# Edge scan with per-tile list building software-pipelined into the next tile, fewer semaphores, activation-table warm-ups and nested gather conditions

A Trainium2 kernel in raw Bass, reviewed for correctness before it was run.

## The reference

~~~python
import numpy as np
import jax
import jax.numpy as jnp
def _softmax(x, axis=-1):
    return jax.nn.softmax(x, axis=axis)
def _gelu(x):
    return jax.nn.gelu(x, approximate=True)
def _silu(x):
    return jax.nn.silu(x)
def _sigmoid(x):
    return jax.nn.sigmoid(x)
def _layernorm(x, axis=-1, eps=1e-05):
    m = jnp.mean(x, axis=axis, keepdims=True)
    v = jnp.var(x, axis=axis, keepdims=True)
    return (x - m) / jnp.sqrt(v + eps)
def _scatter_add(tgt, idx, src, axis=0):
    return tgt.at[idx].add(src)
def _segment_sum(src, seg, n):
    return jax.ops.segment_sum(src, seg, n)
kernel_name = 'mk_adj_preln_d2_adj_r2_d2f1ac'
def setup_inputs(seed: int=0):
    np.random.seed(seed)
    _w = jnp.asarray
    def _rec_inputs():
        import jax
        import jax.numpy as jnp
        _gk = jax.random.key(seed)
        x = -0.000929 + 1 * jax.random.normal(jax.random.fold_in(_gk, 1), (8192, 128), jnp.float32)
        _a = jax.random.bernoulli(jax.random.fold_in(_gk, 2), 0.000976562, (8192, 8192))
        adj = _a.astype(jnp.int32)
        return (x, adj)
    x, adj = _rec_inputs()
    def _L0_gnn_setup():
        import jax, jax.numpy as jnp
        import numpy as np
        N = 4096
        D_IN = 128
        D_OUT = 128
        ALPHA = 0.2
        NEG = -9000000000000000.0
        key = jax.random.key(seed)
        k1, k2, k3, k4 = jax.random.split(key, 4)
        input = jax.random.normal(k1, (N, D_IN), dtype=jnp.float32)
        adj = jax.random.randint(k2, (N, N), 0, 2, dtype=jnp.int32)
        lim_w = 1.414 * np.sqrt(6.0 / (D_IN + D_OUT))
        W = jax.random.uniform(k3, (D_IN, D_OUT), jnp.float32, -lim_w, lim_w)
        lim_a = 1.414 * np.sqrt(6.0 / (2 * D_OUT + 1))
        a = jax.random.uniform(k4, (2 * D_OUT, 1), jnp.float32, -lim_a, lim_a)
        return {'input': input, 'adj': adj, 'W': W, 'a': a}
    _L0_gnn_all = _L0_gnn_setup()
    _L0_gnn_in = {k: v for k, v in _L0_gnn_all.items() if k in ('W', 'a')}
    del _L0_gnn_all
    def _L1_gnn_setup():
        import jax, jax.numpy as jnp
        import numpy as np
        N = 4096
        IN_F = 128
        OUT_F = 128
        ALPHA = 0.2
        NEG_INF = -9000000000000000.0
        key = jax.random.key(seed)
        k1, k2, k3, k4 = jax.random.split(key, 4)
        h = jax.random.normal(k1, (N, IN_F), dtype=jnp.float32)
        adj = jax.random.randint(k2, (N, N), 0, 2, dtype=jnp.int32)
        W = jax.random.normal(k3, (IN_F, OUT_F), dtype=jnp.float32) * (1.0 / np.sqrt(IN_F))
        limit = 1.414 * np.sqrt(6.0 / (2 * OUT_F + 1))
        a = jax.random.uniform(k4, (2 * OUT_F, 1), dtype=jnp.float32, minval=-limit, maxval=limit)
        return {'h': h, 'adj': adj, 'W': W, 'a': a}
    _L1_gnn_all = _L1_gnn_setup()
    _L1_gnn_in = {k: v for k, v in _L1_gnn_all.items() if k in ('W', 'a')}
    del _L1_gnn_all
    return {'x': x, 'adj': adj, 'L0_gnn_W': _L0_gnn_in['W'], 'L0_gnn_a': _L0_gnn_in['a'], 'L1_gnn_W': _L1_gnn_in['W'], 'L1_gnn_a': _L1_gnn_in['a']}
def reference(x, adj, L0_gnn_W, L0_gnn_a, L1_gnn_W, L1_gnn_a):
    import jax
    import jax.numpy as jnp
    def _L0_gnn_ref(input, adj, W, a):
        import jax, jax.numpy as jnp
        import numpy as np
        N = 4096
        D_IN = 128
        D_OUT = 128
        ALPHA = 0.2
        NEG = -9000000000000000.0
        h = input @ W
        a1 = a[:D_OUT, 0]
        a2 = a[D_OUT:, 0]
        e = (h @ a1)[:, None] + (h @ a2)[None, :]
        e = jnp.where(e > 0, e, ALPHA * e)
        e = jnp.where(adj > 0, e, NEG)
        attention = jax.nn.softmax(e, axis=1)
        h_prime = attention @ h
        return jax.nn.elu(h_prime)
    def _L1_gnn_ref(h, adj, W, a):
        import jax, jax.numpy as jnp
        import numpy as np
        N = 4096
        IN_F = 128
        OUT_F = 128
        ALPHA = 0.2
        NEG_INF = -9000000000000000.0
        Wh = h @ W
        a1 = a[:OUT_F, 0]
        a2 = a[OUT_F:, 0]
        s1 = Wh @ a1
        s2 = Wh @ a2
        e = jax.nn.leaky_relu(s1[:, None] + s2[None, :], negative_slope=ALPHA)
        masked = jnp.where(adj > 0, e, NEG_INF)
        attention = jax.nn.softmax(masked, axis=1)
        h_prime = attention @ Wh
        return jax.nn.elu(h_prime)
    h = jnp.maximum(_layernorm(x, axis=-1), 0.0)
    x = x + _L0_gnn_ref(h, adj, L0_gnn_W, L0_gnn_a)
    h = jnp.maximum(_layernorm(x, axis=-1), 0.0)
    x = x + _L1_gnn_ref(h, adj, L1_gnn_W, L1_gnn_a)
    return x
_drawn_inputs = setup_inputs
def setup_inputs(seed=0):
    import zlib
    import numpy as np
    out = dict(_drawn_inputs(seed))
    spreads = {}
    factors = {}
    for name, (base, spread) in spreads.items():
        noise = np.random.default_rng([zlib.crc32(name.encode()), seed]).standard_normal(out[name].shape)
        drawn = base * np.exp(spread * noise) if base else spread * noise
        out[name] = jnp.asarray(drawn.astype(out[name].dtype))
    for name, factor in factors.items():
        out[name] = (out[name] * factor).astype(out[name].dtype)
    return out
~~~

## The kernel before

This version passed the check below.

Parts that the change does not touch are left out, as marked.

~~~python
from contextlib import ExitStack, contextmanager
import concourse.bass as bass
from concourse import mybir
P = 128
ALPHA = 0.2
NEG = -9000000000000000.0
EPS = 1e-5
ALU = mybir.AluOpType
ACT = mybir.ActivationFunctionType
F32 = mybir.dt.float32
BF16 = mybir.dt.bfloat16
I32 = mybir.dt.int32
U32 = mybir.dt.uint32
AX_X = mybir.AxisListType.X
D = 128
S2, S1 = D, D + 1
AUG = D + 2
ONE = D + 2
ROW = D + 4
CAND = 8
SLOTS = 32
DEG, OWN = SLOTS, SLOTS + 1
REC = SLOTS + 4
LOW = 256
def weights_stage(nc, const, W_dram, a_dram):
    L = len(W_dram)
    ident, waug = const["ident"], const["waug"]
    with ExitStack() as ctx:
        w_t = ctx.enter_context(nc.sbuf_tensor("w_t", [P, L, D], F32))
        a21 = ctx.enter_context(nc.sbuf_tensor("a21", [P, L, 2], F32))
        ps_t = ctx.enter_context(nc.psum_tensor("ps_wt", [P, L, D], F32))
        ps_a = ctx.enter_context(nc.psum_tensor("ps_wa", [P, L, 2], F32))
# ... lines 33 to 46 left out
        @block.gpsimd
        def _(pool):
            nc.gpsimd.memset(ident[:], 0.0).then_inc(blank, 1)
            pool.wait_ge(blank, 1)
            nc.gpsimd.affine_select(out=ident[:], in_=ident[:], compare_op=ALU.not_equal, fill=1.0,
                                    base=0, pattern=[[-1, P]], channel_multiplier=1).then_inc(drawn, 1)
        @block.tensor
        def _(pe):
            pe.wait_ge(loaded, 48 * L)
            pe.wait_ge(drawn, 1)
            for l in range(L):
                nc.tensor.transpose(ps_t[:, l, :], waug[:, l, 0:D], ident[:]).then_inc(turned, 1)
            pe.wait_ge(kept, 1)
            for l in range(L):
                nc.tensor.matmul(ps_a[:, l, :], w_t[:, l, :], a21[:, l, :], start=True, stop=True).then_inc(scored, 1)
        @block.vector
        def _(dve):
            nc.vector.memset(const["eps"][:], EPS).then_inc(done, 1)
            dve.wait_ge(turned, L)
            nc.vector.tensor_copy(w_t[:], ps_t[:]).then_inc(kept, 1)
            dve.wait_ge(scored, L)
            nc.vector.tensor_copy(waug[:, :, S2:AUG], ps_a[:]).then_inc(done, 1)
def signal(nc, const, name):
    const["signals"].append(nc.alloc_semaphore(name))
# ... lines 71 to 78 left out
def node_transform(nc, const, layer, x_dram, table, self_rows, s2_line, only_if=None):
    N = x_dram.shape[0]
    tag = "" if only_if is None else "again"
    Q = 4
    STEPS = N // (Q * P)
# ... lines 84 to 88 left out
    with ExitStack() as ctx:
        def sb(name, shape):
            return ctx.enter_context(nc.sbuf_tensor(f"{name}{tag}{layer}", shape, F32))
# ... lines 92 to 104 left out
        ps_h = [ctx.enter_context(nc.psum_tensor(f"ps_h{b}_{tag}{layer}", [P, Q, P], F32)) for b in range(2)]
        ps_w = [ctx.enter_context(nc.psum_tensor(f"ps_w{b}_{tag}{layer}", [P, Q, 256], F32)) for b in range(2)]
        summed = sem("h_summed")
        widened = sem("h_widened")
        averaged = sem("averaged")
        mean_ready = sem("mean_ready")
        line = sb("line", [1, 2, Q * P])
        ps_l = [ctx.enter_context(nc.psum_tensor(f"ps_l{b}_{tag}{layer}", [P, Q * P], F32)) for b in range(2)]
        x_loaded = [sem(f"x_loaded{b}_") for b in range(2)]
        x_padded = sem("x_padded")
        x_hat_free = sem("x_hat_free")
        stat = sem("stat")
        aggr = sem("aggr")
        rooted = sem("rooted")
        inverted = sem("inverted")
        normed = sem("normed")
        turned = sem("turned")
        relued = sem("relued")
        multiplied = sem("multiplied")
        row_ready = sem("row_ready")
# ... lines 125 to 128 left out
        def _(sp):
            with when(sp, only_if):
                with sp.Fori(0, STEPS // 2) as i:
                    for b in range(2):
                        sp.wait_ge(x_padded, 1)
                        sp.wait_ge(stored[b], 48 * i + 48)
                        sp.dma_start(x_in[:, b, :, 0:D], x_v[bass.ds(2 * i + b, 1)].rearrange("o p q d -> (o p) q d")).then_inc(x_loaded[b], 16)
        @block.vector
        def _(dve):
            with when(dve, only_if):
# ... lines 139 to 160 left out
                dve.wait_ge(relued, STEPS)
                nc.vector.reduce_sum(h_sum[:], h_sums[:], AX_X).then_inc(summed, 1)
                dve.wait_ge(summed, 1)
                nc.vector.tensor_copy(h_sum_wide[:], h_sum[:].to_broadcast([P, P])).then_inc(widened, 1)
                dve.wait_ge(averaged, 1)
                nc.vector.tensor_scalar(mean_wh[:], ps_l[0][:, 0:D], 1.0 / N, None, ALU.mult).then_inc(mean_ready, 1)
        @block.scalar
        def _(act):
            with when(act, only_if):
                act.wait_ge(padded, 2)
                act.sem_inc(x_hat_free, 2)
                for b in range(2):
                    act.sem_inc(stored[b], 48)
                with act.Fori(0, STEPS // 2) as i:
                    for b in range(2):
                        s = 2 * i + b
                        act.wait_ge(aggr, Q * s + Q)
                        nc.scalar.activation(std[:, b, :], mv[:, b, :, 1], ACT.Sqrt, bias=eps[:, 0:1]).then_inc(rooted, 1)
                        act.wait_ge(turned, s + 1)
                        nc.scalar.activation(h_t[:, b], ps_h[b][:], ACT.Relu,
                                             accum_out=h_sums[:, bass.ds(s, 1)]).then_inc(relued, 1)
                        act.sem_inc(x_hat_free, 1)
                        act.wait_ge(multiplied, s + 1)
                        act.wait_ge(stored[b], 48 * i + 48)
                        nc.scalar.activation(rows[:, b, :, 0:AUG], ps_w[b][:, :, 0:AUG], ACT.Copy).then_inc(row_ready, 1)
                        nc.scalar.activation(x_in[:, b, :, D:D + 1], ps_w[b][:, :, S1:S1 + 1], ACT.Copy).then_inc(row_ready, 1)
                        nc.scalar.activation(line[:, b], ps_l[b][0:1, :], ACT.Copy).then_inc(row_ready, 1)
                        act.wait_ge(row_ready, 3 * s + 3)
                        act.dma_start(t_v[bass.ds(s, 1)].rearrange("o p q d -> (o p) q d"), rows[:, b]).then_inc(stored[b], 16)
                        act.dma_start(self_v[bass.ds(s, 1)].rearrange("o p q d -> (o p) q d"), x_in[:, b]).then_inc(stored[b], 16)
                        act.dma_start(s2_line[:, bass.ds(s * (Q * P), Q * P)], line[:, b]).then_inc(stored[b], 16)
                for b in range(2):
                    act.wait_ge(stored[b], 48 * (STEPS // 2 + 1))
        @block.tensor
        def _(pe):
            with when(pe, only_if):
                with pe.Fori(0, STEPS // 2) as i:
                    for b in range(2):
                        s = 2 * i + b
                        pe.wait_ge(normed, s + 1)
                        for q in range(Q):
                            op = nc.tensor.transpose(ps_h[b][:, q, :], x_hat[:, b, q, :], ident[:])
                        op.then_inc(turned, 1)
                        pe.wait_ge(relued, s + 1)
                        for q in range(Q):
                            op = nc.tensor.matmul(ps_w[b][:, q, 0:AUG], h_t[:, b, q, :], waug[:, layer, :], start=True, stop=True)
                        op = nc.tensor.matmul(ps_l[b][0:1, :], waug[:, layer, S2:S2 + 1], h_t[:, b].rearrange("p q n -> p (q n)"),
                                              start=True, stop=True)
                        op.then_inc(multiplied, 1)
                pe.wait_ge(widened, 1)
                pe.wait_ge(row_ready, 3 * STEPS)
                nc.tensor.matmul(ps_l[0][:, 0:D], h_sum_wide[:], waug[:, layer, 0:D], start=True, stop=True).then_inc(averaged, 1)
def dense_attention(nc, const, layer, table, s2_line, adj, x_dram, dst, only_if=None):
    N = x_dram.shape[0]
    NB = N // P
    CW = 2048
    NCH = N // CW
    EW = 512
    NE = N // EW
    KQ = EW // P
    BIG = -2.0 * NEG
# ... lines 222 to 226 left out
    with ExitStack() as ctx:
        def sb(name, shape, dt=F32):
            return ctx.enter_context(nc.sbuf_tensor(f"{name}{layer}", shape, dt))
# ... lines 230 to 247 left out
        ps_t = [ctx.enter_context(nc.psum_tensor(f"d_pst{b}_{layer}", [P, KQ, P], F32)) for b in range(2)]
        ps_o = ctx.enter_context(nc.psum_tensor(f"d_pso_{layer}", [P, ONE + 1], F32))
# ... lines 250 to 267 left out
        C_STEP = 4 * NCH
        @block.sync
        def _(sp):
            with when(sp, only_if):
                sp.dma_start(wh[:], t_v).then_inc(resident, 16)
                sp.dma_start(s2b[:], s2_line.to_broadcast([P, N])).then_inc(resident, 16)
                with sp.Fori(0, NB) as t:
# ... lines 275 to 280 left out
                    sp.dma_start(dst_v[bass.ds(t, 1)].rearrange("o p d -> (o p) d"), fin[:]).then_inc(stored, 16)
                sp.wait_ge(stored, 16 * NB + 16)
        @block.vector
        def _(dve):
            with when(dve, only_if):
# ... lines 286 to 289 left out
                with dve.Fori(0, NB) as t:
                    dve.wait_ge(e_free, t + 1)
                    for c in range(NCH):
                        ec = e[:, c * CW:(c + 1) * CW]
                        nc.vector.tensor_scalar(ec, s2b[:, c * CW:(c + 1) * CW], wh[:, bass.ds(t, 1), S1], None, ALU.add).then_inc(step, 1)
                        dve.wait_ge(step, C_STEP * t + 4 * c + 1)
                        nc.vector.scalar_tensor_tensor(ec, ec, ALPHA, ec, ALU.mult, ALU.max).then_inc(step, 1)
                        dve.wait_ge(adj_loaded[c], 16 * t + 16)
                        nc.vector.tensor_scalar(pen[:], adj_in[:, c, :], 0, BIG, ALU.is_gt, ALU.mult).then_inc(step, 1)
                        dve.wait_ge(step, C_STEP * t + 4 * c + 3)
                        dve.sem_inc(adj_free, 1)
                        nc.vector.scalar_tensor_tensor(ec, pen[:], NEG, ec, ALU.add, ALU.min).then_inc(step, 1)
                        dve.wait_ge(step, C_STEP * t + 4 * c + 4)
                        op = nc.vector.reduce_max(mx[:, c:c + 1], ec, AX_X)
                        op.then_inc(maxed, 1)
                    dve.wait_ge(maxed, (NCH + 1) * t + NCH)
                    nc.vector.tensor_reduce(neg_max[:], mx[:], AX_X, ALU.max, negate=True).then_inc(maxed, 1)
                    for c in range(NE):
                        dve.wait_ge(turned, NE * t + c + 1)
# ... lines 309 to 311 left out
                    dve.wait_ge(o_step, 2 * t + 1)
                    nc.vector.tensor_scalar(o[:], ps_o[:, 0:D], rden[:, 0:1], None, ALU.mult).then_inc(o_step, 1)
                    dve.wait_ge(o_step, 2 * t + 2)
                    nc.vector.tensor_scalar(low[:], o[:], 0.0, None, ALU.min).then_inc(low_ready, 1)
                    dve.wait_ge(x_loaded, 16 * t + 16)
                    nc.vector.scalar_tensor_tensor(res[:], o[:], 0.0, x_in[:], ALU.max, ALU.add).then_inc(x_free, 1)
                    dve.wait_ge(x_free, t + 2)
                    dve.wait_ge(ex_ready, t + 1)
                    dve.wait_ge(stored, 16 * t + 16)
                    nc.vector.scalar_tensor_tensor(fin[:], ex[:], -1.0, res[:], ALU.add, ALU.add).then_inc(fin_ready, 1)
        @block.scalar
        def _(act):
            with when(act, only_if):
                act.sem_inc(e_free, 1)
                with act.Fori(0, NB) as t:
                    act.wait_ge(maxed, (NCH + 1) * t + NCH + 1)
                    for c in range(NE):
                        act.wait_ge(turned, NE * t + c + 1 - 2) if c >= 2 else None
                        nc.scalar.activation(p_row[:, c % 2, :], e[:, c * EW:(c + 1) * EW], ACT.Exp,
                                             bias=neg_max[:, 0:1]).then_inc(exped, 1)
                    act.wait_ge(exped, NE * t + NE)
                    act.sem_inc(e_free, 1)
                    act.wait_ge(low_ready, t + 1)
                    nc.scalar.activation(ex[:], low[:], ACT.Exp).then_inc(ex_ready, 1)
        @block.tensor
        def _(pe):
            with when(pe, only_if):
                pe.wait_ge(resident, 32)
                def product(t, c):
                    pe.wait_ge(kept, NE * t + c + 1)
                    for q in range(KQ):
                        op = nc.tensor.matmul(ps_o[:], p_t[:, c % 2, q, :], wh[:, KQ * c + q, 0:ONE + 1],
# ... lines 344 to 346 left out
                with pe.Fori(0, NB) as t:
                    for c in range(NE):
                        pe.wait_ge(exped, NE * t + c + 1)
                        for q in range(KQ):
                            op = nc.tensor.transpose(ps_t[c % 2][:, q, :], p_row[:, c % 2, q * P:(q + 1) * P], ident[:])
# ... lines 352 to 355 left out
def scan_edges(nc, const, adj, keys, crowded):
    N = adj.shape[0]
    NT = N // P
    CW = 2048
    NCH = N // CW
    BW = 512
    NB = CW // BW
    adj_v = adj.rearrange("(t p) (c w) -> t c p w", p=P, w=CW)
    with ExitStack() as ctx:
        def sb(name, shape, dt=F32):
            return ctx.enter_context(nc.sbuf_tensor(name, shape, dt))
        def sem(name):
            return signal(nc, const, name)
        adj_in = sb("s_adj", [P, NCH, CW], I32)
        edge = sb("s_edge", [P, 2, CW], BF16)
        lift = sb("s_lift", [P, P], BF16)
        ones2 = sb("s_ones2", [2, P], BF16)
        col = sb("s_col", [2, N], BF16)
        col_high = sb("s_col_high", [1, N], BF16)
        cand = sb("s_cand", [P, N // BW, CAND])
        rest = sb("s_rest", [P, 2, N // BW * CAND])
        top = sb("s_top", [P, SLOTS])
        ps = [ctx.enter_context(nc.psum_tensor(f"s_ps{b}", [P, NB, BW], F32)) for b in range(2)]
        adj_loaded = [sem(f"s_adj_loaded{c}") for c in range(NCH)]
        adj_free = sem("s_adj_free")
        edge_ready = sem("s_edge_ready")
        edge_free = sem("s_edge_free")
        lifted = sem("s_lifted")
        numbered = sem("s_numbered")
        col_ready = sem("s_col_ready")
        keyed = sem("s_keyed")
        key_free = sem("s_key_free")
        picked = sem("s_picked")
        top_ready = sem("s_top_ready")
        top_free = sem("s_top_free")
        block = ctx.enter_context(nc.Block())
        @block.sync
        def _(sp):
            sp.wait_ge(numbered, 2)
            sp.dma_start(col[1:2, :], col_high[:]).then_inc(col_ready, 16)
            with sp.Fori(0, NT) as t:
                for c in range(NCH):
                    sp.wait_ge(adj_free, NCH * t + c + 1)
                    sp.dma_start(adj_in[:, c, :], adj_v[bass.ds(t, 1), c].rearrange("o p w -> (o p) w")).then_inc(adj_loaded[c], 16)
        @block.gpsimd
        def _(pool):
            nc.gpsimd.memset(lift[:], 0.0).then_inc(lifted, 1)
            pool.wait_ge(lifted, 1)
            nc.gpsimd.affine_select(out=lift[:], in_=lift[:], compare_op=ALU.not_equal, fill=float(N),
                                    base=0, pattern=[[-1, P]], channel_multiplier=1).then_inc(lifted, 1)
            nc.gpsimd.memset(ones2[:], 1.0).then_inc(lifted, 1)
            nc.gpsimd.iota(col[0:1, :], [[0, N // LOW], [1, LOW]], base=0, channel_multiplier=0,
                           allow_small_or_imprecise_dtypes=True).then_inc(numbered, 1)
            nc.gpsimd.iota(col_high[:], [[LOW, N // LOW], [0, LOW]], base=0, channel_multiplier=0,
                           allow_small_or_imprecise_dtypes=True).then_inc(numbered, 1)
        @block.scalar
        def _(act):
            act.sem_inc(adj_free, NCH)
            with act.Fori(0, NT) as t:
                for c in range(NCH):
                    act.wait_ge(adj_loaded[c], 16 * t + 16)
                    act.wait_ge(edge_free, NCH * t + c + 1)
                    nc.scalar.activation(edge[:, c % 2, :], adj_in[:, c, :], ACT.Sign).then_inc(edge_ready, 1)
                    if c >= 1:
                        act.wait_ge(edge_ready, NCH * t + c)
                        act.sem_inc(adj_free, 1)
                act.wait_ge(edge_ready, NCH * t + NCH)
                act.sem_inc(adj_free, 1)
                act.wait_ge(top_ready, t + 1)
                nc.scalar.activation(keys[:, bass.ds(t, 1), :].rearrange("p o k -> p (o k)"), top[:], ACT.Copy).then_inc(top_free, 1)
        @block.tensor
        def _(pe):
            pe.sem_inc(edge_free, 2)
            pe.wait_ge(lifted, 3)
            pe.wait_ge(col_ready, 16)
            with pe.Fori(0, NT) as t:
                for c in range(NCH):
                    pe.wait_ge(key_free, NCH * t + c + 1)
                    for w in range(NB):
                        nc.tensor.matmul(ps[c % 2][:, w, :], ones2[:], col[:, (c * NB + w) * BW:(c * NB + w + 1) * BW],
                                         start=True, stop=False)
                    pe.wait_ge(edge_ready, NCH * t + c + 1)
                    for w in range(NB):
                        op = nc.tensor.matmul(ps[c % 2][:, w, :], lift[:], edge[:, c % 2, w * BW:(w + 1) * BW],
                                              start=False, stop=True)
                    op.then_inc(keyed, 1)
                    pe.wait_ge(keyed, NCH * t + c + 1)
                    pe.sem_inc(edge_free, 1)
        @block.vector
        def _(dve):
            dve.sem_inc(key_free, 2)
            dve.sem_inc(top_free, 1)
            ROUNDS = SLOTS // CAND
            MARKS = NCH + 2 * ROUNDS
            def settled(value):
                dve.wait_ge(picked, value)
                dve.nop(nofuse=True)
            with dve.Fori(0, NT) as t:
                for c in range(NCH):
                    dve.wait_ge(keyed, NCH * t + c + 1)
                    dve.nop(nofuse=True)
                    for w in range(NB):
                        op = nc.vector.max(cand[:, c * NB + w, :], ps[c % 2][:, w, :])
                    op.then_inc(picked, 1)
                    if c >= 1:
                        settled(MARKS * t + c)
                        dve.sem_inc(key_free, 1)
                settled(MARKS * t + NCH)
                dve.sem_inc(key_free, 1)
                nc.vector.reduce_max(crowded[:, bass.ds(t, 1)], cand[:, :, CAND - 1], AX_X).then_inc(picked, 1)
                dve.wait_ge(top_free, t + 1)
                dve.nop(nofuse=True)
                left = cand[:].rearrange("p b k -> p (b k)")
                for r in range(ROUNDS):
                    best = top[:, r * CAND:(r + 1) * CAND]
                    nc.vector.max(best, left).then_inc(picked, 1)
                    if r < ROUNDS - 1:
                        settled(MARKS * t + NCH + 2 * r + 2)
                        nc.vector.match_replace(rest[:, r % 2, :], best, left, imm_value=-2.0 * N).then_inc(picked, 1)
                        settled(MARKS * t + NCH + 2 * r + 3)
                        left = rest[:, r % 2, :]
                dve.wait_ge(picked, MARKS * t + NCH + 2 * ROUNDS)
                dve.sem_inc(top_ready, 1)
def order_rows(nc, const, keys, crowded, records, gathers_of, overflow):
    NT = keys.shape[1]
    N = NT * P
    FAR = float(1 << 20)
    BANK = 512
    with ExitStack() as ctx:
        def sb(name, shape, dt=F32):
            return ctx.enter_context(nc.sbuf_tensor(name, shape, dt))
        def sem(name):
            return signal(nc, const, name)
        valid = sb("o_valid", [P, NT, SLOTS])
        far = sb("o_far", [P, NT, SLOTS])
        degree = sb("o_degree", [P, NT])
# ... lines 492 to 504 left out
        ps_u = ctx.enter_context(nc.psum_tensor("o_ps_u", [P, SLOTS * NT], F32))
        ps_t = ctx.enter_context(nc.psum_tensor("o_ps_t", [P, SLOTS * NT], F32))
# ... lines 507 to 517 left out
        @block.gpsimd
        def _(pool):
            nc.gpsimd.memset(rec[:], 0).then_inc(blank, 1)
            nc.gpsimd.memset(ones_bf[:], 1.0).then_inc(blank, 1)
            nc.gpsimd.memset(one[:], 1.0).then_inc(blank, 1)
            pool.wait_ge(blank, 3)
            nc.gpsimd.affine_select(out=after[:], in_=ones_bf[:], compare_op=ALU.is_ge, fill=0.0,
                                    base=0, pattern=[[-1, P]], channel_multiplier=1).then_inc(drawn, 1)
            nc.gpsimd.iota(falling[:], [[-1, SLOTS]], base=SLOTS - 1, channel_multiplier=0,
                           allow_small_or_imprecise_dtypes=True).then_inc(drawn, 1)
            nc.gpsimd.iota(const["slot"][:], [[1, SLOTS]], base=0, channel_multiplier=0,
                           allow_small_or_imprecise_dtypes=True).then_inc(drawn, 1)
            nc.gpsimd.iota(rec[:, :, OWN:OWN + 1], [[P, NT]], base=0, channel_multiplier=1).then_inc(drawn, 1)
            pool.wait_ge(ranked, 1)
            pool.wait_ge(drawn, 4)
            for t in range(NT):
                pool.indirect_dma_start(records, bass.IndirectOffsetOnAxis(ap=rank_i[:, t:t + 1], axis=0),
                                        rec[:, t, :], None, bounds_check=N - 1, oob_is_err=False).then_inc(scattered, 16)
            pool.wait_ge(scattered, 16 * NT)
            pool.dma_start(head[:].rearrange("o (t a) -> o t a", a=1),
                           records.bitcast(F32).rearrange("(t p) r -> p t r", p=P)[0:1, :, DEG:DEG + 1],
                           allow_slow_non_contiguous=True).then_inc(head_loaded, 16)
        @block.tensor
        def _(pe):
            pe.wait_ge(member_ready, 1)
            pe.wait_ge(drawn, 1)
            flat = member[:].rearrange("p c t -> p (c t)")
            for b in range(0, SLOTS * NT, BANK):
# ... lines 546 to 550 left out
            op.then_inc(counted, 1)
            pe.wait_ge(most_ready, 1)
            nc.tensor.matmul(ps_t[0:1, 0:1], most[:, 3:4], one[:], start=True, stop=True).then_inc(most_summed, 1)
        @block.vector
        def _(dve):
            chain = [0]
            def link(op):
                chain[0] += 1
                op.then_inc(step, 1)
                dve.wait_ge(step, chain[0])
            link(nc.vector.tensor_scalar(valid[:], keys[:], float(N), None, ALU.is_ge))
            link(nc.vector.reduce_sum(degree[:], valid[:], AX_X))
            link(nc.vector.tensor_scalar(bounded[:], degree[:], float(SLOTS - 1), None, ALU.min))
            dve.wait_ge(drawn, 4)
            nc.vector.tensor_tensor(member[:], falling[:].unsqueeze(2).to_broadcast([P, SLOTS, NT]),
                                    bounded[:].unsqueeze(1).to_broadcast([P, SLOTS, NT]), ALU.is_equal).then_inc(member_ready, 1)
            link(nc.vector.scalar_tensor_tensor(far[:], valid[:], -FAR, keys[:], ALU.mult, ALU.add))
            link(nc.vector.tensor_scalar(rec[:, :, 0:SLOTS], far[:], FAR - N, None, ALU.add))
            link(nc.vector.tensor_copy(rec[:].bitcast(F32)[:, :, DEG], degree[:]))
            link(nc.vector.reduce_max(most[:, 0:1], crowded[:], AX_X))
            link(nc.vector.reduce_max(most[:, 1:2], degree[:], AX_X))
            link(nc.vector.tensor_scalar(most[:, 2:3], most[:, 0:1], float(N), None, ALU.is_ge))
            link(nc.vector.tensor_scalar(most[:, 3:4], most[:, 1:2], float(SLOTS), most[:, 2:3], ALU.is_ge, ALU.max))
            dve.wait_ge(counted, 1)
            link(nc.vector.tensor_tensor_scan(upto[:], one[:].to_broadcast([P, SLOTS * NT]), ps_t[:], 0.0, ALU.mult, ALU.add))
            dve.sem_inc(most_ready, 1)
            link(nc.vector.tensor_tensor(upto[:], upto[:], ps_u[:], ALU.subtract))
            link(nc.vector.tensor_tensor(upto[:], upto[:], member[:].rearrange("p c t -> p (c t)"), ALU.mult))
            link(nc.vector.reduce_sum(rank[:], upto[:].rearrange("p (c t) -> p t c", t=NT), AX_X))
# ... lines 580 to 590 left out
def sparse_attention(nc, const, layer, table, self_rows, records, gathers_of, dst):
    N = table.shape[0]
    NT = N // P
    BIG = -2.0 * NEG
# ... lines 595 to 597 left out
    with ExitStack() as ctx:
        def sb(name, shape, dt=F32):
            return ctx.enter_context(nc.sbuf_tensor(f"{name}{layer}", shape, dt))
# ... lines 601 to 621 left out
        rec_loaded = [sem(f"a_rec_loaded{b}_") for b in range(2)]
        rec_free = sem("a_rec_free")
        near_free = sem("a_near_free")
        gathered = [sem(f"a_gathered{b}_") for b in range(2)]
        scattered = [sem(f"a_scattered{b}_") for b in range(2)]
        out_free = sem("a_out_free")
        cleared = sem("a_cleared")
        step = sem("a_step")
        weighed = sem("a_weighed")
        summed = sem("a_summed")
        max_ready = sem("a_max_ready")
        exp_ready = sem("a_exp_ready")
        low_ready = sem("a_low_ready")
        ex_ready = sem("a_ex_ready")
        fin_ready = sem("a_fin_ready")
        block = ctx.enter_context(nc.Block())
        @block.sync
        def _(sp):
            with sp.Fori(0, NT // 2) as i:
                for b in range(2):
                    sp.wait_ge(rec_free, 2 * i + b + 1)
                    sp.dma_start(rec[:, b, :], rec_v[bass.ds(2 * i + b, 1)].rearrange("o p r -> (o p) r")).then_inc(rec_loaded[b], 16)
        @block.gpsimd
        def _(pool):
            for b in range(2):
                nc.gpsimd.memset(near[b][:], 0.0).then_inc(cleared, 1)
            pool.wait_ge(cleared, 2)
            pool.sem_inc(near_free, 2)
            pool.sem_inc(out_free, 2)
            def gather(t, turn, b):
                index = rec[:, b, :].bitcast(U32)
                count = pool.value_load(gathers_of[0:1, bass.ds(t, 1), 0], min_val=0, max_val=SLOTS)
                pool.wait_ge(rec_loaded[b], 16 * turn + 16)
                pool.nop(nofuse=True)
                pool.wait_ge(near_free, t + 1)
                pool.nop(nofuse=True)
                def one(out, src, k):
                    pool.indirect_dma_start(out, None, src, bass.IndirectOffsetOnAxis(ap=index[:, k:k + 1], axis=0),
                                            bounds_check=N - 1, oob_is_err=False).then_inc(gathered[b], 16)
                one(own[b][:], self_rows, OWN)
                for k in range(0, SLOTS, W4):
                    with pool.If(count > k):
                        one(near[b][:, k, :], table, k)
                        for j in range(k + 1, k + W4):
                            with pool.If(count > j):
                                one(near[b][:, j, :], table, j)
            def scatter(t, b):
                pool.wait_ge(fin_ready, t + 1)
                pool.nop(nofuse=True)
                pool.indirect_dma_start(dst, bass.IndirectOffsetOnAxis(ap=own_i[:, b:b + 1], axis=0),
                                        fin[:, b, :], None, bounds_check=N - 1, oob_is_err=False).then_inc(scattered[b], 16)
            gather(0, 0, 0)
            with pool.Fori(0, NT // 2 - 1) as i:
                gather(2 * i + 1, i, 1)
                scatter(2 * i, 0)
                gather(2 * i + 2, i + 1, 0)
                scatter(2 * i + 1, 1)
                for b in range(2):
                    pool.wait_ge(scattered[b], 16 * i + 16)
                    pool.sem_inc(out_free, 1)
            gather(NT - 1, NT // 2 - 1, 1)
            scatter(NT - 2, 0)
            scatter(NT - 1, 1)
            for b in range(2):
                pool.wait_ge(scattered[b], 16 * (NT // 2))
        @block.vector
        def _(dve):
            STEPS = 11
            dve.sem_inc(rec_free, 2)
            dve.wait_ge(cleared, 2)
            with dve.Fori(0, NT // 2) as i:
                for b in range(2):
                    t = 2 * i + b
                    chain = [0]
                    def link(op):
                        chain[0] += 1
                        op.then_inc(step, 1)
# ... lines 699 to 714 left out
                    link(nc.vector.scalar_tensor_tensor(e[:], pen[:], NEG, e[:], ALU.add, ALU.min))
                    nc.vector.tensor_reduce(neg_max[:], e[:], AX_X, ALU.max, negate=True).then_inc(max_ready, 1)
                    dve.wait_ge(exp_ready, t + 1)
                    link(nc.vector.scalar_tensor_tensor(p[:], slot[:], degree, p_all[:], ALU.is_lt, ALU.mult, accum_out=den[:]))
# ... lines 719 to 723 left out
                    def weigh(width):
                        nc.vector.tensor_tensor(parts[:, 0:width, :], near[b][:, 0:width, 0:D],
                                                p[:, 0:width].unsqueeze(2).to_broadcast([P, width, D]), ALU.mult).then_inc(weighed, 1)
                        dve.wait_ge(weighed, 2 * t + 1)
                        nc.vector.reduce_sum(o[:], parts[:, 0:width, :].rearrange("p k d -> p d k"), AX_X).then_inc(weighed, 1)
                    for width in range(W4, SLOTS + 1, W4):
                        if width == W4:
# ... lines 731 to 736 left out
                    dve.wait_ge(weighed, 2 * t + 2)
                    nc.vector.tensor_tensor(o[:], o[:], base[:], ALU.add).then_inc(summed, 1)
                    dve.wait_ge(summed, 2 * t + 1)
                    nc.vector.tensor_scalar(low[:], o[:], 0.0, None, ALU.min).then_inc(low_ready, 1)
                    nc.vector.scalar_tensor_tensor(res[:], o[:], 0.0, own[b][:, 0:D], ALU.max, ALU.add).then_inc(summed, 1)
                    dve.wait_ge(summed, 2 * t + 2)
                    dve.sem_inc(near_free, 1)
                    dve.wait_ge(ex_ready, t + 1)
                    nc.vector.scalar_tensor_tensor(fin[:, b, :], ex[:], -1.0, res[:], ALU.add, ALU.add).then_inc(fin_ready, 1)
        @block.scalar
        def _(act):
            with act.Fori(0, NT) as t:
                act.wait_ge(max_ready, t + 1)
                nc.scalar.activation(p_all[:], e[:], ACT.Exp, bias=neg_max[:, 0:1]).then_inc(exp_ready, 1)
                act.wait_ge(low_ready, t + 1)
                nc.scalar.activation(ex[:], low[:], ACT.Exp).then_inc(ex_ready, 1)
def gat_kernel(nc, x, adj, W0, a0, W1, a1, out):
    N = x.shape[0]
    table = [nc.dram_tensor(f"table{l}", [N, ROW], F32, kind="Internal").ap() for l in range(2)]
    s2_line = [nc.dram_tensor(f"s2_line{l}", [1, N], F32, kind="Internal").ap() for l in range(2)]
    self_rows = [nc.dram_tensor(f"self_rows{l}", [N, ROW], F32, kind="Internal").ap() for l in range(2)]
    x_mid = nc.dram_tensor("x_mid", [N, D], F32, kind="Internal").ap()
    with ExitStack() as ctx:
        def sb(name, shape, dt=F32):
            return ctx.enter_context(nc.sbuf_tensor(name, shape, dt))
# ... lines 762 to 767 left out
            "signals": [],
        }
        weights_stage(nc, const, [W0, W1], [a0, a1])
        node_transform(nc, const, 0, x, table[0], self_rows[0], s2_line[0])
        NT = N // P
        records = nc.dram_tensor("records", [N, REC], I32, kind="Internal").ap()
        gathers_of = sb("gathers_of", [1, NT, 2], I32)
        overflow = sb("overflow", [1, 1], I32)
        with ExitStack() as lists:
            keys = lists.enter_context(nc.sbuf_tensor("keys", [P, NT, SLOTS], F32))
            crowded = lists.enter_context(nc.sbuf_tensor("crowded", [P, NT], F32))
            scan_edges(nc, const, adj, keys, crowded)
            order_rows(nc, const, keys, crowded, records, gathers_of, overflow)
        sparse_attention(nc, const, 0, table[0], self_rows[0], records, gathers_of, x_mid)
        node_transform(nc, const, 1, x_mid, table[1], self_rows[1], s2_line[1])
        sparse_attention(nc, const, 1, table[1], self_rows[1], records, gathers_of, out)
        nc.clear_and_free_semaphores(const["signals"])
        nc.all_engine_barrier()
        dense_attention(nc, const, 0, table[0], s2_line[0], adj, x, x_mid, overflow)
        node_transform(nc, const, 1, x_mid, table[1], self_rows[1], s2_line[1], overflow)
        dense_attention(nc, const, 1, table[1], s2_line[1], adj, x_mid, out, overflow)
_INS = ["x", "adj", "L0_gnn_W", "L0_gnn_a", "L1_gnn_W", "L1_gnn_a"]
def kernel(**inputs):
# ... lines 791 to 796 left out
    for name in _INS:
        a = _np.ascontiguousarray(inputs[name])
        arrays[f"in_{name}"] = a
        args.append(nc.dram_tensor(f"in_{name}", a.shape, _mybir.dt.from_np(a.dtype), kind="ExternalInput").ap())
    out = nc.dram_tensor("out", inputs["x"].shape, _mybir.dt.float32, kind="ExternalOutput").ap()
# ... lines 802 to 805 left out
~~~

## The change

The adjacency scan is restructured so that picking the 32 best keys of one row tile is spread between the candidate `max` instructions of the next tile, with `cand` double-buffered and one extra dummy slot at the front of `keys` and `crowded`. Separate "free" semaphores are folded into `edge_ready`, `keyed` and `picked` by giving each a starting credit, and `edge` gets one slot per chunk. ScalarE issues a dummy Sqrt or Exp early, so that the activation table loads before it is needed. The gather conditions become a nested chain, so a small count leaves after one failed test.

~~~diff
--- before.py
+++ after.py
@@ -111,8 +111,10 @@
         line = sb("line", [1, 2, Q * P])
         ps_l = [ctx.enter_context(nc.psum_tensor(f"ps_l{b}_{tag}{layer}", [P, Q * P], F32)) for b in range(2)]
         x_loaded = [sem(f"x_loaded{b}_") for b in range(2)]
         x_padded = sem("x_padded")
+        warm = sb("warm", [P, 1])
+        warmed = sem("warmed")
         x_hat_free = sem("x_hat_free")
         stat = sem("stat")
         aggr = sem("aggr")
         rooted = sem("rooted")
@@ -168,8 +170,9 @@
         def _(act):
             with when(act, only_if):
                 act.wait_ge(padded, 2)
                 act.sem_inc(x_hat_free, 2)
+                nc.scalar.activation(warm[:], eps[:], ACT.Sqrt).then_inc(warmed, 1)
                 for b in range(2):
                     act.sem_inc(stored[b], 48)
                 with act.Fori(0, STEPS // 2) as i:
                     for b in range(2):
@@ -366,37 +369,35 @@
             return ctx.enter_context(nc.sbuf_tensor(name, shape, dt))
         def sem(name):
             return signal(nc, const, name)
         adj_in = sb("s_adj", [P, NCH, CW], I32)
-        edge = sb("s_edge", [P, 2, CW], BF16)
+        edge = sb("s_edge", [P, NCH, CW], BF16)
         lift = sb("s_lift", [P, P], BF16)
         ones2 = sb("s_ones2", [2, P], BF16)
         col = sb("s_col", [2, N], BF16)
         col_high = sb("s_col_high", [1, N], BF16)
-        cand = sb("s_cand", [P, N // BW, CAND])
+        cand = sb("s_cand", [P, 2, N // BW, CAND])
         rest = sb("s_rest", [P, 2, N // BW * CAND])
         top = sb("s_top", [P, SLOTS])
         ps = [ctx.enter_context(nc.psum_tensor(f"s_ps{b}", [P, NB, BW], F32)) for b in range(2)]
         adj_loaded = [sem(f"s_adj_loaded{c}") for c in range(NCH)]
-        adj_free = sem("s_adj_free")
         edge_ready = sem("s_edge_ready")
-        edge_free = sem("s_edge_free")
         lifted = sem("s_lifted")
         numbered = sem("s_numbered")
         col_ready = sem("s_col_ready")
         keyed = sem("s_keyed")
-        key_free = sem("s_key_free")
         picked = sem("s_picked")
-        top_ready = sem("s_top_ready")
-        top_free = sem("s_top_free")
+        listed = sem("s_listed")
+        blank = sem("s_blank")
+        KEYED0, PICKED0, EDGE0 = NCH, 2, NCH
         block = ctx.enter_context(nc.Block())
         @block.sync
         def _(sp):
             sp.wait_ge(numbered, 2)
             sp.dma_start(col[1:2, :], col_high[:]).then_inc(col_ready, 16)
             with sp.Fori(0, NT) as t:
                 for c in range(NCH):
-                    sp.wait_ge(adj_free, NCH * t + c + 1)
+                    sp.wait_ge(edge_ready, NCH * t + c + 1)
                     sp.dma_start(adj_in[:, c, :], adj_v[bass.ds(t, 1), c].rearrange("o p w -> (o p) w")).then_inc(adj_loaded[c], 16)
         @block.gpsimd
         def _(pool):
             nc.gpsimd.memset(lift[:], 0.0).then_inc(lifted, 1)
@@ -409,77 +410,75 @@
             nc.gpsimd.iota(col_high[:], [[LOW, N // LOW], [0, LOW]], base=0, channel_multiplier=0,
                            allow_small_or_imprecise_dtypes=True).then_inc(numbered, 1)
         @block.scalar
         def _(act):
-            act.sem_inc(adj_free, NCH)
+            act.sem_inc(edge_ready, EDGE0)
             with act.Fori(0, NT) as t:
                 for c in range(NCH):
                     act.wait_ge(adj_loaded[c], 16 * t + 16)
-                    act.wait_ge(edge_free, NCH * t + c + 1)
-                    nc.scalar.activation(edge[:, c % 2, :], adj_in[:, c, :], ACT.Sign).then_inc(edge_ready, 1)
-                    if c >= 1:
-                        act.wait_ge(edge_ready, NCH * t + c)
-                        act.sem_inc(adj_free, 1)
-                act.wait_ge(edge_ready, NCH * t + NCH)
-                act.sem_inc(adj_free, 1)
-                act.wait_ge(top_ready, t + 1)
-                nc.scalar.activation(keys[:, bass.ds(t, 1), :].rearrange("p o k -> p (o k)"), top[:], ACT.Copy).then_inc(top_free, 1)
+                    act.wait_ge(keyed, NCH * t + c + 1)
+                    nc.scalar.activation(edge[:, c, :], adj_in[:, c, :], ACT.Sign).then_inc(edge_ready, 1)
         @block.tensor
         def _(pe):
-            pe.sem_inc(edge_free, 2)
+            pe.sem_inc(keyed, KEYED0)
             pe.wait_ge(lifted, 3)
             pe.wait_ge(col_ready, 16)
             with pe.Fori(0, NT) as t:
                 for c in range(NCH):
-                    pe.wait_ge(key_free, NCH * t + c + 1)
+                    pe.wait_ge(picked, NCH * t + c + 1)
                     for w in range(NB):
                         nc.tensor.matmul(ps[c % 2][:, w, :], ones2[:], col[:, (c * NB + w) * BW:(c * NB + w + 1) * BW],
                                          start=True, stop=False)
-                    pe.wait_ge(edge_ready, NCH * t + c + 1)
+                    pe.wait_ge(edge_ready, EDGE0 + NCH * t + c + 1)
                     for w in range(NB):
-                        op = nc.tensor.matmul(ps[c % 2][:, w, :], lift[:], edge[:, c % 2, w * BW:(w + 1) * BW],
+                        op = nc.tensor.matmul(ps[c % 2][:, w, :], lift[:], edge[:, c, w * BW:(w + 1) * BW],
                                               start=False, stop=True)
                     op.then_inc(keyed, 1)
-                    pe.wait_ge(keyed, NCH * t + c + 1)
-                    pe.sem_inc(edge_free, 1)
         @block.vector
         def _(dve):
-            dve.sem_inc(key_free, 2)
-            dve.sem_inc(top_free, 1)
             ROUNDS = SLOTS // CAND
-            MARKS = NCH + 2 * ROUNDS
+            OPS = 2 * ROUNDS + 1
             def settled(value):
-                dve.wait_ge(picked, value)
+                dve.wait_ge(listed, value)
                 dve.nop(nofuse=True)
-            with dve.Fori(0, NT) as t:
-                for c in range(NCH):
-                    dve.wait_ge(keyed, NCH * t + c + 1)
-                    dve.nop(nofuse=True)
-                    for w in range(NB):
-                        op = nc.vector.max(cand[:, c * NB + w, :], ps[c % 2][:, w, :])
-                    op.then_inc(picked, 1)
-                    if c >= 1:
-                        settled(MARKS * t + c)
-                        dve.sem_inc(key_free, 1)
-                settled(MARKS * t + NCH)
-                dve.sem_inc(key_free, 1)
-                nc.vector.reduce_max(crowded[:, bass.ds(t, 1)], cand[:, :, CAND - 1], AX_X).then_inc(picked, 1)
-                dve.wait_ge(top_free, t + 1)
-                dve.nop(nofuse=True)
-                left = cand[:].rearrange("p b k -> p (b k)")
-                for r in range(ROUNDS):
-                    best = top[:, r * CAND:(r + 1) * CAND]
-                    nc.vector.max(best, left).then_inc(picked, 1)
-                    if r < ROUNDS - 1:
-                        settled(MARKS * t + NCH + 2 * r + 2)
-                        nc.vector.match_replace(rest[:, r % 2, :], best, left, imm_value=-2.0 * N).then_inc(picked, 1)
-                        settled(MARKS * t + NCH + 2 * r + 3)
-                        left = rest[:, r % 2, :]
-                dve.wait_ge(picked, MARKS * t + NCH + 2 * ROUNDS)
-                dve.sem_inc(top_ready, 1)
+            def listing(n, t, b):
+                at = OPS * t + n + 1
+                flat = cand[:, b].rearrange("p b k -> p (b k)")
+                m = n - 1
+                if n == 0:
+                    nc.vector.reduce_max(crowded[:, bass.ds(t, 1)], cand[:, b, :, CAND - 1], AX_X).then_inc(listed, 1)
+                elif n == OPS - 1:
+                    dve.wait_ge(listed, at)
+                    nc.vector.tensor_copy(keys[:, bass.ds(t, 1), :].rearrange("p o k -> p (o k)"), top[:]).then_inc(listed, 1)
+                else:
+                    settled(at)
+                    left = flat if m < 2 else rest[:, (m // 2 - 1) % 2, :]
+                    best = top[:, m // 2 * CAND:(m // 2 + 1) * CAND]
+                    if m % 2 == 0:
+                        nc.vector.max(best, left).then_inc(listed, 1)
+                    else:
+                        nc.vector.match_replace(rest[:, m // 2 % 2, :], best, left, imm_value=-2.0 * N).then_inc(listed, 1)
+            dve.sem_inc(picked, PICKED0)
+            nc.vector.memset(cand[:, 1], 0.0).then_inc(listed, 1)
+            with dve.Fori(0, NT // 2) as i:
+                for b in range(2):
+                    t = 2 * i + b
+                    for c in range(NCH):
+                        dve.wait_ge(keyed, KEYED0 + NCH * t + c + 1)
+                        dve.nop(nofuse=True)
+                        for w in range(NB):
+                            op = nc.vector.max(cand[:, b, c * NB + w, :], ps[c % 2][:, w, :])
+                            if w == NB - 1:
+                                op.then_inc(picked, 1)
+                            if c * NB + w < OPS:
+                                listing(c * NB + w, t, 1 - b)
+            dve.wait_ge(picked, PICKED0 + NCH * NT)
+            for n in range(OPS):
+                listing(n, NT, 1)
 def order_rows(nc, const, keys, crowded, records, gathers_of, overflow):
-    NT = keys.shape[1]
+    NT = keys.shape[1] - 1
     N = NT * P
+    keys, crowded = keys[:, 1:NT + 1, :], crowded[:, 1:NT + 1]
     FAR = float(1 << 20)
     BANK = 512
     with ExitStack() as ctx:
         def sb(name, shape, dt=F32):
@@ -557,18 +556,18 @@
             def link(op):
                 chain[0] += 1
                 op.then_inc(step, 1)
                 dve.wait_ge(step, chain[0])
-            link(nc.vector.tensor_scalar(valid[:], keys[:], float(N), None, ALU.is_ge))
+            link(nc.vector.tensor_scalar(valid[:], keys, float(N), None, ALU.is_ge))
             link(nc.vector.reduce_sum(degree[:], valid[:], AX_X))
             link(nc.vector.tensor_scalar(bounded[:], degree[:], float(SLOTS - 1), None, ALU.min))
             dve.wait_ge(drawn, 4)
             nc.vector.tensor_tensor(member[:], falling[:].unsqueeze(2).to_broadcast([P, SLOTS, NT]),
                                     bounded[:].unsqueeze(1).to_broadcast([P, SLOTS, NT]), ALU.is_equal).then_inc(member_ready, 1)
-            link(nc.vector.scalar_tensor_tensor(far[:], valid[:], -FAR, keys[:], ALU.mult, ALU.add))
+            link(nc.vector.scalar_tensor_tensor(far[:], valid[:], -FAR, keys, ALU.mult, ALU.add))
             link(nc.vector.tensor_scalar(rec[:, :, 0:SLOTS], far[:], FAR - N, None, ALU.add))
             link(nc.vector.tensor_copy(rec[:].bitcast(F32)[:, :, DEG], degree[:]))
-            link(nc.vector.reduce_max(most[:, 0:1], crowded[:], AX_X))
+            link(nc.vector.reduce_max(most[:, 0:1], crowded, AX_X))
             link(nc.vector.reduce_max(most[:, 1:2], degree[:], AX_X))
             link(nc.vector.tensor_scalar(most[:, 2:3], most[:, 0:1], float(N), None, ALU.is_ge))
             link(nc.vector.tensor_scalar(most[:, 3:4], most[:, 1:2], float(SLOTS), most[:, 2:3], ALU.is_ge, ALU.max))
             dve.wait_ge(counted, 1)
@@ -627,8 +626,10 @@
         out_free = sem("a_out_free")
         cleared = sem("a_cleared")
         step = sem("a_step")
         weighed = sem("a_weighed")
+        warm = sb("a_warm", [P, 1])
+        warmed = sem("a_warmed")
         summed = sem("a_summed")
         max_ready = sem("a_max_ready")
         exp_ready = sem("a_exp_ready")
         low_ready = sem("a_low_ready")
@@ -658,14 +659,14 @@
                 def one(out, src, k):
                     pool.indirect_dma_start(out, None, src, bass.IndirectOffsetOnAxis(ap=index[:, k:k + 1], axis=0),
                                             bounds_check=N - 1, oob_is_err=False).then_inc(gathered[b], 16)
                 one(own[b][:], self_rows, OWN)
-                for k in range(0, SLOTS, W4):
+                def slots_from(k):
                     with pool.If(count > k):
                         one(near[b][:, k, :], table, k)
-                        for j in range(k + 1, k + W4):
-                            with pool.If(count > j):
-                                one(near[b][:, j, :], table, j)
+                        if k + 1 < SLOTS:
+                            slots_from(k + 1)
+                slots_from(0)
             def scatter(t, b):
                 pool.wait_ge(fin_ready, t + 1)
                 pool.nop(nofuse=True)
                 pool.indirect_dma_start(dst, bass.IndirectOffsetOnAxis(ap=own_i[:, b:b + 1], axis=0),
@@ -744,8 +745,9 @@
                     dve.wait_ge(ex_ready, t + 1)
                     nc.vector.scalar_tensor_tensor(fin[:, b, :], ex[:], -1.0, res[:], ALU.add, ALU.add).then_inc(fin_ready, 1)
         @block.scalar
         def _(act):
+            nc.scalar.activation(warm[:], const["eps"][:], ACT.Exp).then_inc(warmed, 1)
             with act.Fori(0, NT) as t:
                 act.wait_ge(max_ready, t + 1)
                 nc.scalar.activation(p_all[:], e[:], ACT.Exp, bias=neg_max[:, 0:1]).then_inc(exp_ready, 1)
                 act.wait_ge(low_ready, t + 1)
@@ -773,10 +775,10 @@
         records = nc.dram_tensor("records", [N, REC], I32, kind="Internal").ap()
         gathers_of = sb("gathers_of", [1, NT, 2], I32)
         overflow = sb("overflow", [1, 1], I32)
         with ExitStack() as lists:
-            keys = lists.enter_context(nc.sbuf_tensor("keys", [P, NT, SLOTS], F32))
-            crowded = lists.enter_context(nc.sbuf_tensor("crowded", [P, NT], F32))
+            keys = lists.enter_context(nc.sbuf_tensor("keys", [P, NT + 1, SLOTS], F32))
+            crowded = lists.enter_context(nc.sbuf_tensor("crowded", [P, NT + 1], F32))
             scan_edges(nc, const, adj, keys, crowded)
             order_rows(nc, const, keys, crowded, records, gathers_of, overflow)
         sparse_attention(nc, const, 0, table[0], self_rows[0], records, gathers_of, x_mid)
         node_transform(nc, const, 1, x_mid, table[1], self_rows[1], s2_line[1])
~~~

## The check

The check is the build for the chip, then a run in the instruction-level simulator with its race detector on. The run must end, and the outputs must be finite and agree with the reference within bounds. The ways it can end:

A. it passes
B. a data race: two accesses to the same memory (SBUF, PSUM or DRAM) that nothing orders, a PSUM bank conflict among them
C. a semaphore race: a wait that different increments can meet, or an increment or clear that is not ordered with a wait and can change what the wait sees
D. deadlock or hang: instructions wait on each other for ever, whether the build finds the cycle, the simulator stops, or the run times out
E. NaN or inf turns up in an output or on the way
F. wrong values: finite, but they differ from the reference by more than the check allows
G. a read of memory that was never written or still holds another tile's data, or an access out of bounds
H. the build refuses the kernel: no space, an operand or instruction that the hardware rules do not allow, or a check of the builder such as low-precision accumulation
I. the chip stops the program with an error

## The review, before the run

Sizes: N = 8192, NT = 64, NCH = 4, NB = 4, ROUNDS = 4, OPS = 9.

**Credits and ring reuse**
- `adj_in`: SP waits `edge_ready >= NCH*t + c + 1` with credit 4. For t ≥ 1 this means the Sign of (t-1, c) is done. Safe.
- `edge`: ACT waits `keyed >= NCH*t + c + 1` with credit 4, so PE has finished (t-1, c). PE waits `EDGE0 + NCH*t + c + 1`. Safe.
- `ps`: PE waits `picked >= NCH*t + c + 1` with credit 2. For group g this proves group g-2 was consumed, which is the last user of `ps[c % 2]`. The two tensors fill separate sets of four banks. Safe.
- Each merged semaphore is raised by one engine, and the credit precedes any data increment that depends on it. No wait is ambiguous, and no cycle appears.

**Counts of `listed`**
- The memset gives 1 and each tile adds 9. Step n waits `OPS*t + n + 1`, which is exactly everything before it.
- The loop ends at 577. Tail step 1 waits 578, reached by tail step 0.

**List logic**
- m = 0..6 alternates `max` and `match_replace` through `flat`, rest 0, rest 1, rest 0. `top` is complete before the copy at n = 8.
- Slot 0 takes the zeros. Tile t-1 lands in slot t, and `order_rows` reads `1:NT+1`. Correct.
- Overwriting `cand[:, b]` is safe. The previous tile's reads at n = 0..2 are finished by its step 3 wait.

**Step n == 0, the doubtful place**
- `nc.vector.reduce_max(crowded[:, bass.ds(t, 1)], cand[:, b, :, CAND - 1], AX_X)` has no wait in its branch. It reads all 16 blocks of the other `cand` half.
- Blocks 12..15 were written by the four `max` instructions of group (t-1, 3), the last of which raises `picked`.
- The only wait ahead of it in tile t is `keyed >= KEYED0 + NCH*t + 1`. PE raised that after `picked >= NCH*t + 1`. With credit 2 this proves NCH*t - 1 groups done, so the last is (t-1, 2). Group (t-1, 3) is not covered.
- For t = 1: `picked >= 5` proves three groups, while the read needs four.
- On the first trip the same read takes `cand[:, 1]` from `nc.vector.memset(cand[:, 1], 0.0)`. That raises `listed` to 1, but n == 0 never waits on it. `keyed` proves nothing about the memset, because the credit to `picked` comes before it.
- Only VectorE program order remains, with one unrelated `max` in between. The Trainium skill's VectorE page says the per-op drain does not make a same-engine read after a write safe. It also reports that one intervening op hid the stale read on silicon, so real values may be right. A detector that orders completions by semaphores has no edge here.
- The old code put `settled(MARKS * t + NCH)` before this reduction. The new tail has `dve.wait_ge(picked, PICKED0 + NCH * NT)`. The other listing steps keep their waits although a `max` separates them too. The loop's n == 0 is the exception.
- Steps 1 and later are safe: waiting for the reduction's `listed` also covers older VectorE work.

**Other places**
- The warm activations read `eps`, set in an earlier block. Their outputs are never read, and block ends already ordered the old unwaited copy into `keys`.
- SBUF grows by about 9 KiB. The semaphore count changes by about one; `s_blank` is unused and harmless.
- The nested `If` selects the same slots as before. Depth 32 is a small build risk.
- Key numerics are unchanged, and the copy stays fp32.

Least trust: the unguarded `reduce_max` at n == 0, first against the memset and then against the last candidate group of the previous tile. The remaining doubt is whether the detector accepts same-engine order with one instruction between.

A 0.27, B 0.60, C 0.02, D 0.02, E 0.01, F 0.02, G 0.02, H 0.03, I 0.01

Forecast: B.

## The result

The version failed with a data race.

~~~text
RaceCondition: Single-core race (core 0)
READ(s_cand) without proper synchronization with prior op WRITE(s_cand) which is DVE instruction #217, but this READ is only synchronized with DVE instructions through #216.
Prior Instruction I-513 : DVE Memset out=[dt.float32@s_cand_set+128:[[256, 128], [1, 128]]] mode=Const constant=0  update:S[s_listed]++1
Current Instruction I-528 : DVE TensorReduce out=[dt.float32@crowded_set:R[DVE_tmp_529][[65, 128], [1, 1]]] in=[dt.float32@s_cand_set+135:[[256, 128], [8, 16]]] op=AluOpType.max axis=AxisListType.X  update:S[s_listed]++1
~~~

## The repair

A later version passed the same check. Against the failing version:

~~~diff
--- before.py
+++ after.py
@@ -382,19 +382,19 @@
         adj_loaded = [sem(f"s_adj_loaded{c}") for c in range(NCH)]
         edge_ready = sem("s_edge_ready")
         lifted = sem("s_lifted")
         numbered = sem("s_numbered")
         col_ready = sem("s_col_ready")
         keyed = sem("s_keyed")
         picked = sem("s_picked")
         listed = sem("s_listed")
         blank = sem("s_blank")
-        KEYED0, PICKED0, EDGE0 = NCH, 2, NCH
+        KEYED0, PICKED0, EDGE0, LISTED0 = NCH, 2, NCH, 1
         block = ctx.enter_context(nc.Block())
         @block.sync
         def _(sp):
             sp.wait_ge(numbered, 2)
             sp.dma_start(col[1:2, :], col_high[:]).then_inc(col_ready, 16)
             with sp.Fori(0, NT) as t:
                 for c in range(NCH):
                     sp.wait_ge(edge_ready, NCH * t + c + 1)
                     sp.dma_start(adj_in[:, c, :], adj_v[bass.ds(t, 1), c].rearrange("o p w -> (o p) w")).then_inc(adj_loaded[c], 16)
@@ -435,49 +435,51 @@
                     op.then_inc(keyed, 1)
         @block.vector
         def _(dve):
             ROUNDS = SLOTS // CAND
             OPS = 2 * ROUNDS + 1
             def settled(value):
                 dve.wait_ge(listed, value)
                 dve.nop(nofuse=True)
             def listing(n, t, b):
-                at = OPS * t + n + 1
+                at = LISTED0 + OPS * t + n
                 flat = cand[:, b].rearrange("p b k -> p (b k)")
                 m = n - 1
                 if n == 0:
+                    dve.wait_ge(picked, PICKED0 + NCH * t)
                     nc.vector.reduce_max(crowded[:, bass.ds(t, 1)], cand[:, b, :, CAND - 1], AX_X).then_inc(listed, 1)
                 elif n == OPS - 1:
                     dve.wait_ge(listed, at)
                     nc.vector.tensor_copy(keys[:, bass.ds(t, 1), :].rearrange("p o k -> p (o k)"), top[:]).then_inc(listed, 1)
                 else:
                     settled(at)
                     left = flat if m < 2 else rest[:, (m // 2 - 1) % 2, :]
                     best = top[:, m // 2 * CAND:(m // 2 + 1) * CAND]
                     if m % 2 == 0:
                         nc.vector.max(best, left).then_inc(listed, 1)
                     else:
                         nc.vector.match_replace(rest[:, m // 2 % 2, :], best, left, imm_value=-2.0 * N).then_inc(listed, 1)
             dve.sem_inc(picked, PICKED0)
-            nc.vector.memset(cand[:, 1], 0.0).then_inc(listed, 1)
+            dve.sem_inc(listed, LISTED0)
+            nc.vector.memset(cand[:, 1], 0.0).then_inc(blank, 1)
+            dve.wait_ge(blank, 1)
             with dve.Fori(0, NT // 2) as i:
                 for b in range(2):
                     t = 2 * i + b
                     for c in range(NCH):
                         dve.wait_ge(keyed, KEYED0 + NCH * t + c + 1)
                         dve.nop(nofuse=True)
                         for w in range(NB):
                             op = nc.vector.max(cand[:, b, c * NB + w, :], ps[c % 2][:, w, :])
                             if w == NB - 1:
                                 op.then_inc(picked, 1)
                             if c * NB + w < OPS:
                                 listing(c * NB + w, t, 1 - b)
-            dve.wait_ge(picked, PICKED0 + NCH * NT)
             for n in range(OPS):
                 listing(n, NT, 1)
 def order_rows(nc, const, keys, crowded, records, gathers_of, overflow):
     NT = keys.shape[1] - 1
     N = NT * P
     keys, crowded = keys[:, 1:NT + 1, :], crowded[:, 1:NT + 1]
     FAR = float(1 << 20)
     BANK = 512
     with ExitStack() as ctx:
~~~

## Which parts matter

Each of these was run through the same check:

- the repair without its part at lines 444 to 444 (from `at = OPS * t + n + 1`) of the failing version: passed the check
- the repair without its part at lines 474 to 474 (from `dve.wait_ge(picked, PICKED0 + NCH * NT)`) of the failing version: passed the check
- only the part of the repair at lines 391 to 391 (from `KEYED0, PICKED0, EDGE0 = NCH, 2, NCH`) of the failing version: failed with a data race, as before
- only the part of the repair at lines 448 to 448 (from `nc.vector.reduce_max(crowded[:, bass.ds(t, 1)], cand[:, b, :, CAND - 1`) of the failing version: failed with a data race, as before
- only the part of the repair at lines 474 to 474 (from `dve.wait_ge(picked, PICKED0 + NCH * NT)`) of the failing version: failed with a data race, as before
- the repair without its part at lines 448 to 448 (from `nc.vector.reduce_max(crowded[:, bass.ds(t, 1)], cand[:, b, :, CAND - 1`) of the failing version: failed with a data race, as before

## Why

The fault is the `n == 0` branch of `listing`: `nc.vector.reduce_max(crowded[:, bass.ds(t, 1)], cand[:, b, :, CAND - 1], AX_X)`. It reads one element of every block of a half of `cand`, and in the loop no wait that covers all the writers of that half comes before it. The version before had `settled(MARKS * t + NCH)` ahead of this reduction.

**The reported pair.** Each half of `cand` holds 16 × 8 = 128 elements per partition.
- The memset writes from `s_cand_set+128`, which is `cand[:, 1]`.
- The reduction reads from `+135` with step 8 and count 16, which is element 7 of each block of that half. Its output offset is held in a register, so this is the copy in the loop, called as `listing(0, t, 1)` with loop `b` = 0.
- On later trips of `i`, half 1 has been rewritten by 16 `max` instructions. Step 1 at `t` = 0 waits for `listed` to reach 2, which covers the memset, so the pair with the memset belongs to `i` = 0, `t` = 0.

The memset raises `listed` to 1, but step 0 never waits on `listed`. The wait ahead of it is `dve.wait_ge(keyed, KEYED0 + NCH * t + c + 1)`. PE's part of that chain takes its `picked` from `dve.sem_inc(picked, PICKED0)`, which stands before the memset. So `keyed` orders VectorE work only up to a point before the memset. That fits "through #216" against a write that is #217.

**A second hole in the same line.** At `t` = 1 the reduction reads half 0, whose blocks 12 to 15 come from group (0, 3).
- The `keyed` wait proves that PE passed `picked >= 5`. With the credit of 2, that is three finished groups, (0, 0) to (0, 2).
- The last `listed` wait in tile 0 is step 8, at `c` = 2, `w` = 0, before group (0, 3) is issued.
- Nothing orders the read after group (0, 3), and each later tile repeats the pattern.

**What repairs it.** The repair adds two waits, one for each writer.
- `dve.wait_ge(picked, PICKED0 + NCH * t)` in step 0 requires all `4t` earlier groups. At `t` = 0 it asks for 2, which the credit already meets, so it says nothing about the memset. Alone it failed.
- `then_inc(blank, 1)` on the memset with `dve.wait_ge(blank, 1)` orders the memset before the loop. The repair without the `picked` wait still failed with a data race. The pair is not printed; by the count above, the `t` = 1 read is the first one left.

`dve.sem_inc(listed, LISTED0)` replaces the count that the memset used to give `listed`. The constant on the `KEYED0` line serves it and the `at` line, and alone it failed.

These waits are on the completion of the real writers, so they cure the fault and do not merely silence the check.

**What is neutral.** `at = LISTED0 + OPS * t + n` has the same value as before, and the repair passed without it. Deleting the wait ahead of the tail is tidying: at `t` = 64 the new step-0 wait asks for the same `PICKED0 + NCH * NT`. The repair passed with the old wait kept, and the deletion alone failed. Leaving out both neutral parts together was not run.

**Not settled.** The blank/`listed` lines were not run alone. A shorter form that keeps the memset on `listed` and adds `dve.wait_ge(listed, 1)` before the loop, beside the `picked` wait, was not run.

## On a chip

Harm is possible but not shown: the Trainium skill's VectorE page says that the drain does not make a same-engine read after a write safe, yet it also measured that one intervening VectorE op removed the stale read, and one `max` stands in between here. By the code, a stale read at `t` = 0 would spoil only `crowded` slot 0, which `order_rows` skips. In later tiles it could hide or invent a crowded block and so misjudge the overflow that selects the dense path.

## The review in hindsight

The forecast was right, and so was the first failing pair: "first against the memset and then against the last candidate group of the previous tile". The deciding step was to follow `keyed` back through PE to the `picked` it had waited for and to subtract the credit of 2: "For t = 1: `picked >= 5` proves three groups, while the read needs four." Asking the same of the first trip showed that the credit precedes the memset.

The runs of parts bear out both halves. The `picked` wait alone still failed, and the repair without it failed too.

One link was not drawn: the review noted that slot 0 takes the zeros and that `order_rows` reads `1:NT+1`, but not that the reduction in the first reported pair therefore writes only slot 0 of `crowded`, which nothing reads. The second pair is therefore the one that could matter to the outputs.

## What to carry to other kernels

When "free" semaphores are folded into progress counts with a starting credit, subtract the credit at every wait and list which instructions the remaining count proves finished. About the waiting engine's own earlier work, a wait that comes back through another engine proves no more than that engine had waited for, directly or through others, here two groups behind. In a software-pipelined loop, check the first step of each stage separately for the first trip, where an initial fill is the writer, and for the steady state, where the last group of the previous trip is. Program order on VectorE counts as no order for a read after a write.
